# A change to a kernel

A Trainium2 kernel in raw Bass. Each change is traced through the code before it is run; then its result is given, and at the end why.

## The inputs

From the reference program:

~~~python
kernel_name = 'mk_xattn_ffn_d1_seqx_r4_c2f571'
~~~

The reference program's inputs, by name, type and shape:

~~~text
x: float32 [8, 512, 512]
ctx_2048: float32 [8, 64, 512]
itok_Sx4_0_63: int32 [512, 4]
L0_xattn_desc_router: float32 [64, 512]
L0_xattn_W_q: float32 [512, 512]
L0_xattn_b_q: float32 [512]
L0_ffn_Wg: float32 [8, 512]
L0_ffn_W1: float32 [1792, 512]
L0_ffn_W2: float32 [512, 1792]
L0_ffn_W3: float32 [1792, 512]
L0_ffn_A1: float32 [8, 32, 512]
L0_ffn_B1: float32 [8, 1792, 32]
L0_ffn_A2: float32 [8, 32, 1792]
L0_ffn_B2: float32 [8, 512, 32]
L0_ffn_A3: float32 [8, 32, 512]
L0_ffn_B3: float32 [8, 1792, 32]
~~~

## The kernel

This version passes the check below. Parts that the changes do not touch are left out, as marked.

~~~python
import concourse.bass as bass
from concourse import mybir
from contextlib import ExitStack
P = 128
B, S, H, F = 8, 512, 512, 1792
N, TOK = 64, 4
E, R = 8, 32
ER = E * R
KC = H // P
TT = S // P
FC = F // P
PAIRS = FC // 2
EPS = 1e-5
FAR = 3.0e38
SCALE = float(H) ** -0.5
MIXED = 1
FIRST_FINE = 4
SUB = S // 2
PURE = 2 * (FIRST_FINE - MIXED)
FINE = 2 * (B - FIRST_FINE)
HALF = E // 2
NCLASS = 8
WIDE = 3
# ... lines 24 to 30 stand in the diff
UPB, DNB, LORA = 2 * KC * P, H, 2 * 2 * P
RING = 5
f32 = mybir.dt.float32
f32r = mybir.dt.float32r
bf16 = mybir.dt.bfloat16
i32 = mybir.dt.int32
# ... lines 37 to 42 left out
def fine(b):
    return b >= FIRST_FINE
def pure(b):
    return MIXED <= b < FIRST_FINE
def half(u):
    return slice(u * SUB, (u + 1) * SUB)
HALVES = [(u, s) for u in range(2) for s in range(2)]
def up_loads(b):
    return 2 * len(HALVES) if fine(b) else len(HALVES)
def up_loads_at(b, n):
    return sum(PAIRS * up_loads(x) for x in range(1, b)) + n * up_loads(b)
# ... lines 54 to 60 stand in the diff
    return 4 * b
def gs_at(b):
    return sum(1 if fine(x) else 2 for x in range(b))
def a_tiles(b):
    return 0 if b == B else 2 if fine(b) else 4
def pair_tiles(b):
    return len(parts(b)) + TT
DP_AT = [4]
for _b in range(B):
    DP_AT.append(DP_AT[-1] + PAIRS * pair_tiles(_b) + a_tiles(_b + 1))
def dp_pair(b, g):
    return DP_AT[b] + g * pair_tiles(b) + (a_tiles(b + 1) if g == PAIRS - 1 else 0)
def dp_o(b, g, i):
    return dp_pair(b, g) + len(parts(b)) + i
def dp_a(b, t):
    return t if b == 0 else dp_pair(b - 1, PAIRS - 1) - a_tiles(b) + t
# ... lines 77 to 85 left out
def stands(c, u):
    return c >= 2 if u >= 3 else 1 <= c < FC - 1
# ... lines 88 to 92 left out
W_ORDER += [(made_in(c, u), u) for c in range(FC) for u in range(5) if stands(c, u)]
# ... lines 94 to 102 left out
for _c in range(FC):
    for _u in range(5):
        if stands(_c, _u):
            _same = [w_piece(c, u) for c in range(FC) for u in range(5)
                     if stands(c, u) and (u == 4) == (_u == 4) and w_piece(c, u) < w_piece(_c, _u)]
            W_FREE[_c, _u] = max(_same) + 1 if _same else 0
W_WIDTH = (H, H, LORA, H, ER)
def down_in(b, c):
    last = FC - 4 if late(b) else FC - 2
# ... lines 112 to 114 left out
def begun(b):
    return 1 <= b <= FIRST_FINE
def ending(b, g):
    return b == B - 1 and g == PAIRS - 1
EX = E + 1
WS = N + EX
GROUPS = ((0, 4), (4, 6), (6, 7), (7, 8))
POOLED = 2
GROUP_IN = {hi: g for g, (lo, hi) in enumerate(GROUPS[:-1])}
PAD = 8
def group_of(g):
    lo, hi = GROUPS[g]
    return lo * TT, (hi - lo) * TT
# ... lines 128 to 131 left out
def masked_units(b):
    if fine(b):
# ... lines 134 to 137 left out
def stack(m):
    return [slice(x * P // 2, (x + 1) * P // 2) for x in (m, 1 - m)]
# ... lines 140 to 144 left out
def frees_tile(b, n):
    return not pure(b) and last_of_tile(masked_units(b), n)
def lows_at(b, n):
    return sum(not frees_tile(x, i) for x in range(b + 1) for i in range(n + 1 if x == b else len(masked_units(x))))
def build(nc, io, out):
# ... lines 150 to 157 stand in the diff
        def sb(name, shape, dt=f32, at=ctx):
            return at.enter_context(nc.sbuf_tensor(name, shape, dt))
        def pair(name, shape, dt=f32):
            return [sb(f"{name}{j}", shape, dt) for j in range(2)]
        def sem(name):
            return ctx.enter_context(nc.semaphore(name))
        def bank(name):
            return ctx.enter_context(nc.psum_tensor(name, [P, 512], f32))
        ident = sb("ident", [P, P])
        A_sel = sb("A_sel", [P, 2, 2, KC, 2, P], f32r)
        B2_sel = sb("B2_sel", [P, 2, 2, H], f32r)
        upb, upl = [sb("upb0", [P, 2, 2, H], f32r)], [sb("upl0", [P, 2, 2, 2, P], f32r)]
        acc, tab = [sb("acc0", [P, TT, H])], pair("tab", [P, TT, TABLE])
        xn, xs = pair("xn", [P, H]), sb("xs", [P, KC, S])
# ... lines 172 to 178 left out
        up_nat = sb("up_nat", [P, UPB + LORA], at=natural)
        dn_nat = sb("dn_nat", [P, DNB + ER], at=natural)
        with ExitStack() as early:
            def fr(name, shape, dt=f32):
                return sb(name, shape, dt, early)
            desc_nat, wg_nat, bq_nat = fr("desc_nat", [N, H]), fr("wg_nat", [E, H]), fr("bq_nat", [KC, P])
            wq_nat, bq_col, bq_wide = fr("wq_nat", [P, KC, H]), fr("bq_col", [P, KC]), fr("bq_wide", [P, KC, P])
# ... lines 186 to 188 left out
            ctx_in = fr("ctx_in", [N, B, H])
# ... lines 190 to 192 left out
            row = [fr(f"row{r}", [P, TT, H]) for r in range(RING)]
            tbl = fr("tbl", [P, B * TT, TABLE])
            zeros = fr("zeros", [P, NCLASS * AREA // P * TABLE // 8])
            junk = [fr(f"junk{r}", [P, H]) for r in range(4)]
# ... lines 197 to 242 left out
        def up_tile(j, u, s):
            return (upm if u else upl)[j][:, s, :, :, :]
        def dn_base(b, g, j):
            if ending(b, g):
                return A_sel[:, 0, j, :, :, :].rearrange("p k s c -> p (k s c)").rearrange("p (s c) -> p s c", s=2)
            return dnb[j][:, :, :]
        def s_words(b, c):
            j = c % 2
            if ending(b, c // 2):
                return am_hi[:, 0, j, 1, :], am_lo[:, 0, j, 1, :]
            return s_hi[j][:, :], s_lo[j][:, :]
        def dn_tile(j, u, s):
            return (dnm if u else dnl)[j][:, s, :, :]
        upb.append(sb("upb1", [P, 2, 2, H], f32r))
        upl.append(sb("upl1", [P, 2, 2, 2, P], f32r))
        dnb, dnl = pair("dnb", [P, 2, DNB], f32r), pair("dnl", [P, 2, 2, P], f32r)
        xt_hi, xt_lo = sb("xt_hi", [P, KC, S], f32r), sb("xt_lo", [P, KC, S], f32r)
        am_hi, am_lo = sb("am_hi", [P, 2, 2, 2, S], f32r), sb("am_lo", [P, 2, 2, 2, S], f32r)
# ... lines 261 to 267 left out
        acc.append(sb("acc1", [P, TT, H]))
# ... lines 269 to 273 left out
        def dn_from(c):
            return row[1][:, :, :].rearrange("p i c -> p (i c)")[:, 0:DNB + ER] if c == 1 else dn_nat
# ... lines 276 to 306 left out
        ab_out = sem("ab_out")
        up_out = [sem(f"up_out{j}") for j in range(2)]
        dn_out = [sem(f"dn_out{j}") for j in range(2)]
        w1_in, w3_in = [sem(f"w1_in{j}") for j in range(2)], [sem(f"w3_in{j}") for j in range(2)]
        upl_in = [sem(f"upl_in{j}") for j in range(2)]
        dn_in = [sem(f"dn_in{j}") for j in range(2)]
        as_in, bs_in = sem("as_in"), sem("bs_in")
# ... lines 314 to 316 left out
        xst_ready, xst_done = sem("xst_ready"), sem("xst_done")
        selt_ready, selt_done = sem("selt_ready"), sem("selt_done")
        x1_out, cls_zero = sem("x1_out"), sem("cls_zero")
        spread_made, mask_made, mask_taken = sem("spread_made"), sem("mask_made"), sem("mask_taken")
        plan_consts, eix_done, class_step = sem("plan_consts"), sem("eix_done"), sem("class_step")
# ... lines 322 to 328 stand in the diff
        gate, p_done, q_done, s_done = sem("gate"), sem("p_done"), sem("q_done"), sem("s_done")
        ph, qh, sh, sl = sem("ph"), sem("qh"), sem("sh"), sem("sl")
        g_prod, g_done, gh, gl = sem("g_prod"), sem("g_done"), sem("gh"), sem("gl")
        y_out = sem("y_out")
        block = ctx.enter_context(nc.Block())
# ... lines 334 to 336 left out
        def _(sp):
# ... lines 338 to 344 left out
            def load_up_nat(c):
                rows, up_nat = slice(c * P, (c + 1) * P), up_from(c)
                for name, col in (("W1", 0), ("W3", H)):
                    sp.dma_start(up_nat[:, col:col + H], io[name][rows, :]).then_inc(up_one_in if c == 1 else up_nat_in, 16)
                for name, col in (("B1", 2 * H), ("B3", 2 * H + ER)):
                    sp.dma_start(up_nat[:, col:col + ER].rearrange("p (e r) -> p e r", e=E),
                                 io[name][:, rows, :].rearrange("e f r -> f e r")).then_inc(up_one_in if c == 1 else up_nat_in, 16)
            def load_dn_nat(c):
                rows, dn_nat = slice(c * P, (c + 1) * P), dn_from(c)
                sp.dma_start(dn_nat[:, 0:H].rearrange("p (k f) -> p k f", k=KC),
                             io["W2"][:, rows].rearrange("(k p) f -> p k f", p=P)).then_inc(dn_one_in if c == 1 else dn_nat_in, 16)
                sp.dma_start(dn_nat[:, H:H + ER].rearrange("p (a f) -> p a f", a=2),
                             io["A2"].rearrange("e r f -> (e r) f")[:, rows].rearrange("(a p) f -> p a f", p=P))\
                  .then_inc(dn_one_in if c == 1 else dn_nat_in, 16)
            def flat(t):
                return t.bitcast(f32)
            def store_up(c):
                j = c % 2
                sp.wait_ge(wlo, w_up_ready(c))
                sp.dma_start(upb_scr[c, :, :], flat(upb[j][:, :, :, :]).rearrange("p m s c -> p (m s c)"))\
# ... lines 365 to 389 stand in the diff
                    sp.wait_ge(idx_done, ready)
                    chosen[n] = sp.value_load(picks[0:1, n:n + 1], min_val=0, max_val=most)
                return chosen[n]
            def tile_of(b, u, s):
                return pick(s * PURE + 2 * (b - MIXED) + u, 3, 1)
            def window_of(b, u, s):
# ... lines 396 to 408 stand in the diff
                                 upb_scr[c, :, m * 2 * H:(m + 1) * 2 * H]).then_inc(done, 16)
            def load_up_lora(b, c):
# ... lines 411 to 421 stand in the diff
                load_up_base(b, c)
                load_up_lora(b, c)
# ... lines 424 to 450 stand in the diff
                        to = flat(B2_sel[:, u, :, :]).rearrange("p s c -> p (s c)")[s * P // 2:(s + 1) * P // 2, :]
                        src = b2_windows[bass.ds(window_of(b, u, s), 2), :, :].rearrange("o r x -> (o r) x")
                        sp.dma_start(to, src).then_inc(bs_in, 16)
            sp.dma_start(wq_nat[:, :, :], io["W_q"].rearrange("(k p) d -> p k d", p=P)).then_inc(wq_in, 16)
            for b in range(RING):
# ... lines 456 to 488 left out
            for c in range(FC):
                if c < FC - 1:
                    if 1 <= c < FC - 2:
# ... lines 492 to 501 left out
            for b in range(1, B):
                load_dn(b, 0)
                for c in range(FC):
                    if c + 2 < FC:
                        load_up(b, c + 2)
                    elif b < B - 1:
                        load_up_base(b + 1, c + 2 - FC)
                    if c == FC - 1:
                        load_dn(b, PAIRS - 1)
                    if c + 2 >= FC and b < B - 1:
                        load_up_lora(b + 1, c + 2 - FC)
                    if down_in(b, c) is not None:
# ... lines 514 to 521 stand in the diff
            def scatter_rows(g, some):
                first, n = group_of(g)
                pool.wait_ge(pos_done, g + 1)
                if g == 0:
                    pool.wait_ge(cls_zero, 128)
                for k in (first + i for i in some):
                    pool.indirect_dma_start(
                        out=cls_scr[:, :], out_offset=bass.IndirectOffsetOnAxis(ap=pos_u[:, k:k + 1], axis=0),
# ... lines 530 to 537 left out
            def classes(g):
                k, n = group_of(g)
                every = slice(k, k + n)
# ... lines 541 to 575 left out
                while d < n:
                    to = pf_p[0] if last is not pf_p[0] else pf_p[1]
                    step(pool.tensor_tensor(to[:, PAD:PAD + n, :], last[:, PAD:PAD + n, :],
                                            last[:, PAD - d:PAD + n - d, :], ALU.add))
                    last, d = to, 2 * d
# ... lines 581 to 594 left out
            def gather_tables(b):
# ... lines 596 to 599 left out
                for i in range(TT):
                    k = b * TT + i
                    pool.indirect_dma_start(
                        out=tab[b % 2][:, i, :], out_offset=None, in_=cls_scr[:, :],
                        in_offset=bass.IndirectOffsetOnAxis(ap=idx[:, k:k + 1], axis=0))\
                        .then_inc(tab_in if b else tab_first[i], 16)
            def gather_rows(b):
# ... lines 607 to 612 left out
                for i in range(TT):
# ... lines 614 to 617 left out
                    pool.indirect_dma_start(
                        out=acc[b % 2][:, i, :], out_offset=None, in_=x1_scr[:, :],
                        in_offset=bass.IndirectOffsetOnAxis(ap=ids[b % 2][:, i:i + 1], axis=0))\
# ... lines 621 to 623 left out
            def load_masks(b):
# ... lines 625 to 627 left out
                for s in range(2):
                    for x in range(2):
                        if fine(b):
                            src = hot_scr[b, C_PAIR + 2 * s:C_PAIR + 2 * s + 2, :]
                            pool.dma_start(mask[b % 2][x * P // 2:(x + 1) * P // 2, s, 0, :],
                                           src.unsqueeze(1).to_broadcast([2, R, S])).then_inc(mask_in, 16)
                        else:
                            src = hot_scr[b, s * E + x * HALF:s * E + (x + 1) * HALF, :]
                            pool.dma_start(mask[b % 2][:, s, x, :],
                                           src.unsqueeze(1).to_broadcast([HALF, R, S])).then_inc(mask_in, 16)
# ... lines 638 to 642 left out
            def load_rw(b):
                pool.wait_ge(rw_out, 16 * (b + 1))
                if b:
                    pool.wait_ge(gate, 2 * FC * b)
                for s in range(2):
                    pool.dma_start(rw[:, s, :], rw_scr[b, s, :].partition_broadcast(P)).then_inc(rw_in, 16)
            def scatter_out(b):
                pool.wait_ge(ids_done, b + 1)
                for i in range(TT):
                    pool.wait_ge(dp_free, dp_o(b, PAIRS - 1, i) + 1)
                    pool.indirect_dma_start(
                        out=out_rows, out_offset=bass.IndirectOffsetOnAxis(ap=ids[b % 2][:, i:i + 1], axis=0),
# ... lines 655 to 666 left out
            pool.memset(w_score[:, :, WS - 1:WS], 1.0 / H).then_inc(consts, 1)
# ... lines 668 to 696 left out
            pool.affine_select(out=spread[:, :, :], in_=spread[:, :, :], compare_op=ALU.is_ge, fill=0.0,
                               base=0, pattern=[[P, 4], [1, P]], channel_multiplier=-R).then_inc(spread_made, 1)
            pool.wait_ge(spread_made, 2)
            pool.affine_select(out=spread[:, :, :], in_=spread[:, :, :], compare_op=ALU.is_ge, fill=0.0,
                               base=R - 1, pattern=[[-P, 4], [-1, P]], channel_multiplier=R).then_inc(spread_made, 1)
# ... lines 702 to 715 left out
            for b in range(B):
                if b < B - 1:
                    if b + 1 in (MIXED, FIRST_FINE):
                        pool.wait_ge(idx_done, 4 if fine(b + 1) else 2)
# ... lines 720 to 727 left out
        def _(pe):
            def product(dst, operands, start):
                passes = []
                for x in operands:
                    if len(x) == 4:
                        lh, ll, rh, rl = x
                        passes += [(lh, rh), (lh, rl), (ll, rh)]
                    else:
                        passes += [x]
                for y, (lhs, rhs) in enumerate(passes):
                    mm = pe.matmul(dst, lhs, rhs, start=start and y == 0, stop=y == len(passes) - 1,
                                   skip_group_check=True)
                return mm
# ... lines 741 to 751 left out
            def scores(b):
                for x in range(2):
# ... lines 754 to 756 left out
                    c = slice(x * 2 * P, (x + 1) * 2 * P)
# ... lines 758 to 806 left out
            def ranks(g):
# ... lines 808 to 815 left out
                dst = rank_bank[g][:, P:P + n * NCLASS]
                pe.matmul(dst, tri[:, :], c3[g][:, PAD:PAD + n, :], start=True, stop=False)
                pe.matmul(dst, ones[:, :], m2[:, first:first + n, :], start=False, stop=True).then_inc(rank_ready, 1)
# ... lines 819 to 880 left out
            def piece(c, u, dst):
                if u == 2:
                    cols = [2 * H + m * ER + t * P for t in range(2) for m in range(2)]
                else:
                    at = H if u in (1, 4) else 0
                    cols = [at + q * P for q in range(W_WIDTH[u] // P)]
                src = up_from(c) if u < 3 else dn_from(c)
                for n, q in enumerate(cols):
                    mm = pe.transpose(dst[:, n * P:(n + 1) * P], src[:, q:q + P], ident[:, :])
# ... lines 890 to 916 left out
            def turn_rows(b, i, dst):
                pe.wait_ge(xr_done, TT * b + (i + 1))
                for k in range(KC):
                    mm = pe.transpose(dst[:, k * P:(k + 1) * P], xn[i % 2][:, k * P:(k + 1) * P], ident[:, :])
# ... lines 921 to 926 left out
                        pe.wait_ge(tab_first[i], 16)
                    mm = pe.transpose(fb[0:TABLE, i * P:(i + 1) * P], tab[b % 2][:, i, :], ident[:, :])
                mm.then_inc(selt_ready, 1)
            def base(j, m):
                return [(upb[j][:, m, 0, k * P:(k + 1) * P], upb[j][:, m, 1, k * P:(k + 1) * P],
# ... lines 932 to 945 stand in the diff
                if DP_FREE_AT[k]:
                    pe.wait_ge(dp_free, DP_FREE_AT[k])
                if k == DP_LATE + 2:
                    pe.wait_ge(wlo, w_piece(FC - 1, 3) + 1)
                return dp[dp_bank(k)]
            def a_tile(b, t):
                dst = dp_tile(dp_a(b, t))
                if fine(b):
                    pe.wait_ge(as_in, 16 * a_loads_at(b))
                    for u in range(2):
                        for k in range(KC):
                            if t == 0 and u == 0:
                                pe.wait_ge(xt_ready, b * KC + (k + 1))
                            mm = product(dst[:, half(u)], [(A_sel[:, u, t, k, 0, :], A_sel[:, u, t, k, 1, :],
# ... lines 960 to 963 left out
                for k in range(KC):
                    if t == 0:
                        pe.wait_ge(xt_ready, b * KC + (k + 1) if b else TT)
                    mm = product(dst[:, :], [(A_sel[:, x, m, k, 0, :], A_sel[:, x, m, k, 1, :], xt_hi[:, k, :],
                                              xt_lo[:, k, :])], k == 0)
                mm.then_inc(dp_ready, 1)
            def down_inputs(b, g):
                for j in range(2):
                    if b:
                        pe.wait_ge(dn_in[j], 16 * ((b - 1) * PAIRS + g + 1 + dn_loads_at(b, g + 1)))
                    else:
                        pe.wait_ge(wlo, w_dn_ready(2 * g + j))
                pe.wait_ge(sl, b * FC + 2 * g + 2)
            def down_g(b, g):
                k = dp_pair(b, g)
                for s, t in parts(b):
                    hi, lo = (q_hi, q_lo) if s else (p_hi, p_lo)
                    dst = dp_tile(k)
                    if b < MIXED:
                        mm = product(dst[:, :], [(dnl[j][:, t, 0, :], dnl[j][:, t, 1, :], hi[j][:, :], lo[j][:, :])
                                                 for j in range(2)], True)
                    else:
                        for u in range(2):
                            c = half(u)
                            if fine(b):
                                ops = [(dn_tile(j, u, s)[:, 0, :], x[:, c]) for j in range(2) for x in (hi[j], lo[j])]
                            else:
                                ops = [(dn_tile(j, u, s)[:, 0, :], dn_tile(j, u, s)[:, 1, :], hi[j][:, c], lo[j][:, c])
                                       for j in range(2)]
                            mm = product(dst[:, c], ops, True)
                    mm.then_inc(dp_ready, 1)
                    k += 1
            def down_o(b, g, i):
                dst = dp_tile(dp_o(b, g, i))
                c = slice(i * P, (i + 1) * P)
                ops = []
                for j in range(2):
                    (hi, lo), w = s_words(b, 2 * g + j), dn_base(b, g, j)
                    ops.append((hi[:, c], lo[:, c], w[:, 0, :], w[:, 1, :]))
                return product(dst[:, :], ops, True)
            def finish_o(b, i):
                c = slice(i * P, (i + 1) * P)
                dst = dp[dp_bank(dp_o(b, PAIRS - 1, i))]
                words = [(0, i // 2)] if fine(b) else [(t, t) for t in range(2)]
                product(dst[:, :], [(p_hi[x][:, c], p_lo[x][:, c], B2_sel[:, t, 0, :], B2_sel[:, t, 1, :])
# ... lines 1009 to 1032 left out
            def x1_base(b, c):
                n, j = b * FC + c, c % 2
                if b:
                    pe.wait_ge(w1_in[j], 16 * ((b - 1) * PAIRS + c // 2 + 1))
# ... lines 1037 to 1040 left out
                product(xA[:, :], base(j, 0), True).then_inc(x1base, 1)
            def chunk(b, c):
                n, j = b * FC + c, c % 2
                loads = (b - 1) * PAIRS + c // 2 + 1
# ... lines 1045 to 1051 left out
                product(xB[:, :], base(j, 1), True).then_inc(x3base, 1)
                weights_at(b, c, 1)
                if c == FC - 1 and late(b):
                    down_inputs(b, PAIRS - 2)
                    down_g(b, PAIRS - 2)
                    if b < B - 1:
                        down_os(b, PAIRS - 2)
                if c == 0 and pure(b):
# ... lines 1060 to 1065 stand in the diff
                lora(b, j, 0, 0, xA).then_inc(x1a, 1)
                lora(b, j, 0, 1, xA2).then_inc(x1b, 1)
                weights_at(b, c, 2)
                prepare_next(b + 1, c)
                pe.wait_ge(seed3, n + 1)
                lora(b, j, 1, 0, xB).then_inc(x3a, 1)
# ... lines 1072 to 1074 left out
                elif (b, c) == (B - 1, FC - 1):
                    down_os(b, PAIRS - 2)
# ... lines 1077 to 1092 left out
            for b in range(B):
                for c in range(FC):
# ... lines 1095 to 1098 left out
                down_inputs(b, PAIRS - 1)
                down_g(b, PAIRS - 1)
                for i in range(3):
                    down_o(b, PAIRS - 1, i)
# ... lines 1103 to 1105 left out
                if fine(b):
# ... lines 1107 to 1109 left out
                down_o(b, PAIRS - 1, 3)
                finish_o(b, 3)
        @block.scalar
        def _(act):
            squared, logs = [0], [0]
            def squares(src, out):
# ... lines 1116 to 1118 left out
                act.activation(junk[n % 4][:, :], src, ACT.Square, accum_out=out).then_inc(sq, 1)
# ... lines 1120 to 1134 left out
            def take_rows(b, some):
                if b:
                    act.wait_ge(sct_ready, b)
                for i in some:
                    act.wait_ge(rows_ready, TT * b + (i + 1))
                    act.activation(xs_f[:, :, i * P:(i + 1) * P], pt[i][:, :].rearrange("p (k t) -> p k t", k=KC),
                                   ACT.Copy).then_inc(rows_done, 1)
            def take_scores(b):
# ... lines 1143 to 1145 left out
                act.activation(sc_t[:, :], p_sc[:, :], ACT.Copy).then_inc(sct_done, 1)
# ... lines 1147 to 1149 left out
            def take_weights(b):
# ... lines 1151 to 1153 left out
                act.activation(wd_t[:, :], p_wd[0:N, :], ACT.Copy).then_inc(wdt_done, 1)
# ... lines 1155 to 1162 left out
            for k in range(KC):
                act.wait_ge(ctx_ready, k + 1)
                act.activation(ctx_t[:, k, :], pt[k][:, :], ACT.Copy).then_inc(ctx_done, 1)
# ... lines 1166 to 1191 left out
            for u in range(4):
                x, m = u // 2, u % 2
                act.wait_ge(small_t, u + 1)
                act.activation(A_sel[:, x, m, :, 0, :], small_bank[u][:, :].rearrange("p (k c) -> p k c", k=KC),
                               ACT.Copy).then_inc(small_hi, 1)
            for x in range(2):
                act.wait_ge(small_t, 5 + x)
                act.activation(B2_sel[:, x, 0, :], small_bank[x][:, :], ACT.Copy).then_inc(small_hi, 1)
            def piece_hi(n, c, u, src):
# ... lines 1201 to 1212 stand in the diff
                    dst, s = dnl[j][:, :, 0, :], src[:, 0:ER].rearrange("p (t c) -> p t c", t=2)
                act.activation(dst, s, ACT.Copy).then_inc(whi, 1)
            def weights_at(b, c, u):
                if b == 0 and stands(c, u):
                    piece_hi(w_piece(c, u), c + 1 if u < 3 else c, u, w_bank(u))
            def normal_row(b, i):
                if b == 0:
                    act.wait_ge(got_first[i], 16)
                elif i == 0:
                    act.wait_ge(got, 16 * TT * b)
                    if pure(b - 1):
                        act.wait_ge(am_low, lows_at(b - 1, len(masked_units(b - 1)) - 1))
# ... lines 1225 to 1229 left out
                act.activation(xn[i % 2][:, :], acc[b % 2][:, i, :], ACT.Identity, bias=t[:, i, C_NB:C_NB + 1],
                               scale=t[:, i, C_RS:C_RS + 1]).then_inc(xr_done, 1)
            def take_turned(b, i, src):
# ... lines 1233 to 1235 left out
                act.activation(xs[:, :, i * P:(i + 1) * P], src[:, :].rearrange("p (k t) -> p k t", k=KC), ACT.Copy)\
                   .then_inc(xst_done, 1)
            def take_table(b):
# ... lines 1239 to 1244 left out
                act.activation(hot_t[:, :], fb[0:TABLE, :], ACT.Copy).then_inc(selt_done, 1)
                act.activation(sel_t[:, :], fb[0:TABLE, :], ACT.Copy).then_inc(selt_done, 1)
            def xt_split(b):
                for k in range(KC):
                    act.activation(xt_hi[:, k, :], xs[:, k, :], ACT.Copy).then_inc(xt_hi_done, 1)
            def masked_hi(b):
# ... lines 1251 to 1258 stand in the diff
                n, j = b * FC + c, c % 2
                g = c // 2 - 1
                act.wait_ge(p_done, n + 1)
                if j == 0 and (g >= 0 or b):
                    act.wait_ge(dp_ready, dp_o(b, g, 0) if g >= 0 else DP_AT[b])
                act.activation(p_hi[j][:, :], gate0[j][:, :], ACT.Copy).then_inc(ph, 1)
                act.wait_ge(q_done, n + 1)
                act.activation(q_hi[j][:, :], gate1[j][:, :], ACT.Copy).then_inc(qh, 1)
# ... lines 1267 to 1271 left out
                act.activation(s_words(b, c)[0], s_raw[:, :], ACT.Copy).then_inc(sh, 1)
# ... lines 1273 to 1284 left out
            def chunk(b, c):
                n, j = b * FC + c, c % 2
# ... lines 1287 to 1289 left out
                act.activation(xA2[:, :], xA[:, :], ACT.Copy).then_inc(seed1, 1)
# ... lines 1291 to 1294 left out
                act.activation(xB2[:, :], xB[:, :], ACT.Copy).then_inc(seed3, 1)
                weights_at(b, c, 1)
                if c == FC - 1:
# ... lines 1298 to 1309 left out
                if c != FC - 2 or not late(b):
# ... lines 1311 to 1319 left out
            for i in range(TT):
                act.wait_ge(xst_ready, i + 1)
                act.activation(xt_hi[:, :, i * P:(i + 1) * P], turn_bank[i][:, :].rearrange("p (k t) -> p k t", k=KC),
                               ACT.Copy).then_inc(xst_done, 1)
# ... lines 1324 to 1326 left out
            for b in range(B):
                for c in range(FC):
# ... lines 1329 to 1331 left out
                for x in range(1 if fine(b) else 2):
                    act.wait_ge(g_done, gs_at(b) + (x + 1))
                    act.activation(p_hi[x][:, :], g_acc[:, 0, x, :], ACT.Copy).then_inc(gh, 1)
        @block.vector
        def _(v):
# ... lines 1337 to 1354 left out
            def variance(b, mean, ssq, vv, nt, at, ve):
                link(v.scalar_tensor_tensor(nt[:, b, :], mean, -1.0, mean, ALU.mult, ALU.mult))
                v.wait_ge(sq, at)
                link(v.scalar_tensor_tensor(vv[:, b, :], ssq[:, b, :], 1.0 / H, nt[:, b, :], ALU.mult, ALU.add))
# ... lines 1359 to 1427 left out
            def classes(g):
                k, n = group_of(g)
                every = slice(k, k + n)
# ... lines 1431 to 1457 left out
                while d < n:
                    to = pf[0] if last is not pf[0] else pf[1]
                    link(v.tensor_tensor(to[:, PAD:PAD + n, :], last[:, PAD:PAD + n, :],
                                         last[:, PAD - d:PAD + n - d, :], ALU.add))
                    last, d = to, 2 * d
# ... lines 1463 to 1472 left out
            def slot_weights(g):
                k, n = group_of(g)
                every = slice(k, k + n)
# ... lines 1476 to 1497 left out
            def running(src, n, dst, limit=None):
                t = part[:, 0:n, 0:n]
                link(v.tensor_tensor(t, wide(src.unsqueeze(1), [P, n, n]), upto[:, 0:n, 0:n], ALU.mult))
                link(v.tensor_reduce(dst[:, 1:n + 1], t, axis=AXIS.X, op=ALU.add))
                if limit is not None:
                    link(v.tensor_scalar(dst[:, 1:n + 1], dst[:, 1:n + 1], float(limit), None, ALU.min))
# ... lines 1504 to 1507 left out
            def piece_rows(n, k):
                at = at_tile[:, 0:n]
                link(v.tensor_tensor(past[:, 0:n, :], wide(at.unsqueeze(2), [P, n, NCLASS]),
# ... lines 1511 to 1514 left out
                link(v.tensor_tensor(moved[:, 0:n], moved[:, 0:n], at, ALU.add))
                v.tensor_copy(idx[:, k:k + n], moved[:, 0:n]).then_inc(idx_done, 1)
            def plan():
# ... lines 1518 to 1536 left out
                for w, (lo, hi) in enumerate(((0, 2), (2, 6), (6, 8))):
                    ins = v.tensor_scalar(pure8[:, lo:hi], before8[:, lo:hi], end3[:, w:w + 1], -1.0, ALU.subtract, ALU.mult)
# ... lines 1539 to 1552 left out
            def plan_fine():
# ... lines 1554 to 1556 left out
                piece_rows(FINE_TILES, FIRST_FINE * TT)
# ... lines 1558 to 1580 left out
            v.scalar_tensor_tensor(w_score[:, :, 0:N + E], wide(p_wd[:, 0:N + E].unsqueeze(1), [P, KC, N + E]), -1.0 / H,
# ... lines 1582 to 1609 left out
            def small_lo_part(u):
                v.wait_ge(small_hi, u + 1)
                if u < 4:
                    at = (slice(None), u // 2, u % 2)
                    h, lo = A_sel[at + (slice(None), 0)], A_sel[at + (slice(None), 1)]
                    src = small_bank[u][:, :].rearrange("p (k c) -> p k c", k=KC)
                else:
                    h, lo, src = B2_sel[:, u - 4, 0, :], B2_sel[:, u - 4, 1, :], small_bank[u - 4][:, :]
                v.tensor_tensor(lo, src, h.bitcast(f32), ALU.subtract).then_inc(small_lo, 1)
            def piece_lo(n, c, u, src):
                v.wait_ge(whi, n + 1)
                j = c % 2
                if u < 2:
# ... lines 1623 to 1631 stand in the diff
                    h, lo = dnl[j][:, :, 0, :], dnl[j][:, :, 1, :]
                    s = src[:, 0:ER].rearrange("p (t c) -> p t c", t=2)
                v.tensor_tensor(lo, s, h.bitcast(f32), ALU.subtract).then_inc(wlo, 1)
            def weights_at(b, c, u):
                if b == 0 and stands(c, u):
                    piece_lo(w_piece(c, u), c + 1 if u < 3 else c, u, w_bank(u))
            def take_ids(b):
                v.wait_ge(tab_in, 16 * TT * b)
                if b >= 2:
                    v.wait_ge(y_out, 16 * TT * (b - 1))
                v.tensor_copy(ids[b % 2][:, :], tab[b % 2][:, :, C_ID]).then_inc(ids_done, 1)
            def xt_low(b, k):
                v.wait_ge(xt_hi_done, (b - 1) * KC + (k + 1))
# ... lines 1645 to 1658 stand in the diff
                def low(n):
                    t, m, s, x = units[n]
                    at = (slice(None), m, s, x)
                    v.wait_ge(amh, UNIT_AT[b] + n + 1)
                    v.tensor_tensor(am_lo[at], xn[n % 2][:, :], am_hi[at].bitcast(f32), ALU.subtract)\
                     .then_inc(dp_free if frees_tile(b, n) else am_low, 1)
                if b:
                    v.wait_ge(mask_in, 16 * masks_at(b))
                if fine(b):
                    masked_fine(b)
                    return
                for n, (t, m, s, x) in enumerate(units):
                    src = dp[dp_bank(dp_a(b, t))]
# ... lines 1672 to 1680 left out
                    elif n >= 2:
                        v.wait_ge(am_low, lows_at(b, n - 2))
                    if pure(b):
                        link(v.tensor_tensor(xn[n % 2][:, :], src[:, :], mask[b % 2][:, s, 1, :], ALU.mult))
                        if s == 1:
                            v.sem_inc(dp_free, 1)
                        v.tensor_tensor(xn[n % 2][:, :], xn[n % 2][:, :], xs[:, 2 * m + s, :], ALU.add).then_inc(am_raw, 1)
                    else:
                        v.tensor_tensor(xn[n % 2][:, :], src[:, :], mask[b % 2][:, s, x, :], ALU.mult)\
                         .then_inc(am_raw, 1)
# ... lines 1691 to 1705 left out
            def out_add(b, g, i):
                k = dp_o(b, g, i)
                v.wait_ge(dp_ready, k + 1)
                to = acc[b % 2][:, i, :]
                v.tensor_tensor(to, dp[dp_bank(k)][:, :], to, ALU.add).then_inc(dp_free, 1)
            def lows(b, c):
                n, j = b * FC + c, c % 2
# ... lines 1713 to 1719 left out
                hi, lo = s_words(b, c)
                v.tensor_tensor(lo, s_raw[:, :], hi.bitcast(f32), ALU.subtract).then_inc(sl, 1)
            def chunk(b, c):
                n, j = b * FC + c, c % 2
                weights_at(b, c, 0)
                weights_at(b, c, 1)
                if c == FC - 1:
# ... lines 1727 to 1729 left out
                    if late(b):
                        g_adds(b, PAIRS - 2)
# ... lines 1732 to 1734 left out
                    if late(b):
                        if b < B - 1:
                            for i in range(TT):
                                out_add(b, PAIRS - 2, i)
# ... lines 1739 to 1760 left out
                if (b, c) == (B - 1, FC - 1):
                    out_add(b, PAIRS - 2, 0)
                if c != FC - 2 or not late(b):
                    lows(b, c)
                if (b, c) == (B - 1, FC - 1):
                    for i in range(1, TT):
                        out_add(b, PAIRS - 2, i)
# ... lines 1768 to 1782 left out
            for i in range(TT):
                v.wait_ge(xst_done, i + 1)
                at = (slice(None), slice(None), slice(i * P, (i + 1) * P))
                v.tensor_tensor(xt_lo[at], turn_bank[i][:, :].rearrange("p (k t) -> p k t", k=KC),
                                xt_hi[at].bitcast(f32), ALU.subtract).then_inc(xt_ready, 1)
# ... lines 1788 to 1791 left out
            for b in range(B):
                for c in range(FC):
# ... lines 1794 to 1796 left out
                g_adds(b, PAIRS - 1)
                if b:
                    v.wait_ge(mask_in, 16 * masks_at(b))
                v.wait_ge(dp_free, dp_o(b, PAIRS - 1, 0))
                if fine(b):
                    for s in range(2):
                        for x in range(2):
                            src, to = slice(x * P // 2, (x + 1) * P // 2), slice(s * P // 2, (s + 1) * P // 2)
                            v.tensor_tensor(g_acc[to, int(x != s), 1, :], g_acc[src, s, 0, :], mask[b % 2][src, s, 0, :],
# ... lines 1806 to 1812 left out
                if fine(b):
# ... lines 1814 to 1818 left out
                for x in range(1 if fine(b) else 2):
# ... lines 1820 to 1822 left out
                for i in range(TT):
                    out_add(b, PAIRS - 1, i)
# ... lines 1825 to 1828 left out
def kernel(**inputs):
# ... lines 1830 to 1839 left out
    out = nc.dram_tensor("out_0", (B, S, H), _mybir.dt.float32, kind="ExternalOutput").ap()
# ... lines 1841 to 1843 left out
~~~

## The check

Each version is built for the chip and then run in the instruction-level simulator with its race detector on. The run must end, and the outputs must be finite and agree with the reference within bounds. A version can fail by a data race, a semaphore race, a deadlock, NaN or inf, wrong values, a read of memory that it has not written, or a refusal by the build. The simulator fills memory that was never written with NaN and refuses most reads of bytes that still belong to an earlier tile.

## Change 1, to the kernel above

~~~diff
--- before.py
+++ after.py
@@ -24,7 +24,11 @@
 AREA = B * S
 PURE_TILES, FINE_TILES = PURE * SUB // P, FINE * SUB // P
 SLOT_WIN = ((0, 1, 0, 0, 2, 2, 10, 11), (2, 3, 10, 12, 10, 12, 12, 13))
-WIN, WRAP = 10 * R, (HALF + 1) * R
+PITCH = 10
+WIN, WRAP = PITCH * R, (HALF + 1) * R
+PARTS = [(q, slice(q * R, (q + 2) * R), slice(0, 2 * R)) for q in range(3)]
+PARTS += [(3, slice(3 * R, 4 * R), slice(0, R)), (3, slice(0, R), slice(R, 2 * R))]
+A_STORES, DN_STORES, UP_STORES = 4 * len(PARTS), 2 + 2 * len(PARTS), 3
 C_HOT, C_PAIR = 0, 2 * E
 C_RW, C_RS, C_NB, C_ID = 2 * E + 4, 2 * E + 6, 2 * E + 7, 2 * E + 8
 TABLE = 32
@@ -54,7 +58,7 @@
 def dn_loads_at(b, n):
     return len(HALVES) * ((b - 1) * PAIRS + n)
 def a_loads_at(b):
-    return 2 * len(HALVES) * (b - FIRST_FINE + 1)
+    return len(HALVES) * (b - FIRST_FINE + 1)
 def b2_loads_at(b):
     return len(HALVES) * (b - FIRST_FINE + 1)
 def masks_at(b):
@@ -150,8 +154,9 @@
     def dram(name, shape, dt=f32):
         return nc.dram_tensor(name, shape, dt, kind="Internal").ap()
     upb_scr, upl_scr = dram("upb_scr", (FC, P, 2 * UPB)), dram("upl_scr", (FC, 2 * WIN, 2 * 2 * P))
-    dnb_scr, dnl_scr = dram("dnb_scr", (FC, P, 2 * DNB)), dram("dnl_scr", (FC, P, 2 * WIN + P))
-    a_scr, b2_scr = dram("a_scr", (P, 2 * KC * 2, 2 * WIN)), dram("b2_scr", (2 * WIN, 2 * H))
+    dnb_scr, dnl_scr = dram("dnb_scr", (FC, P, 2 * DNB)), dram("dnl_scr", (FC, 2, P, 2 * P))
+    dnw_scr = dram("dnw_scr", (FC, 2 * PITCH, P, 2, 2 * R))
+    a_scr, b2_scr = dram("a_scr", (2 * PITCH, P, 2 * KC, 2, 2 * R)), dram("b2_scr", (2 * WIN, 2 * H))
     cls_scr, x1_scr = dram("cls_scr", (NCLASS * AREA, TABLE)), dram("x1_scr", (AREA, H))
     hot_scr, rw_scr = dram("hot_scr", (B, C_RW, S), bf16), dram("rw_scr", (B, 2, S))
     with ExitStack() as ctx:
@@ -322,7 +327,7 @@
         hot_out, rw_out, mask_in, rw_in = sem("hot_out"), sem("rw_out"), sem("mask_in"), sem("rw_in")
         xt_hi_done, xt_ready = sem("xt_hi_done"), sem("xt_ready")
         dp_ready, dp_free = sem("dp_ready"), sem("dp_free")
-        am_raw, amh, am_low = sem("am_raw"), sem("amh"), sem("am_low")
+        am_raw, amh, am_low, am_two = sem("am_raw"), sem("amh"), sem("am_low"), sem("am_two")
         x1base, x3base, seed1, seed3 = sem("x1base"), sem("x3base"), sem("seed1"), sem("seed3")
         x1a, x1b, x3a, x3b = sem("x1a"), sem("x1b"), sem("x3a"), sem("x3b")
         silu0, silu1 = sem("silu0"), sem("silu1")
@@ -365,25 +370,28 @@
                   .then_inc(up_out[j], 16)
                 rows = upl_scr[c, :, :].rearrange("(t p) x -> p t x", t=2)
                 for to, at in ((slice(0, P), slice(0, P)), (slice(P, WRAP), slice(0, WRAP - P))):
-                    sp.dma_start(rows[to, :, :], flat(upl[j][at, :, :, :, :]).rearrange("p t m s c -> p t (m s c)"))\
+                    sp.dma_start(rows[to, :, :], flat(upl[j][at, :, :, :, :]).rearrange("p t s m c -> p t (s m c)"))\
                       .then_inc(up_out[j], 16)
             def store_dn(c):
                 j = c % 2
                 sp.wait_ge(wlo, w_dn_ready(c))
                 sp.dma_start(dnb_scr[c, :, :].rearrange("p (s c) -> p s c", s=2), flat(dnb[j][:, :, :]))\
                   .then_inc(dn_out[j], 16)
-                cols = dnl_scr[c, :, 0:2 * WIN].rearrange("p (a x) -> p a x", a=4)
-                for to, at in ((slice(0, P), slice(0, P)), (slice(P, WRAP), slice(0, WRAP - P))):
-                    sp.dma_start(cols[:, :, to], flat(dnl[j][:, :, :, at]).rearrange("p t s c -> p (t s) c"))\
-                      .then_inc(dn_out[j], 16)
-            def store_small():
+                sp.dma_start(dnl_scr[c, :, :, :].rearrange("t p x -> p t x"),
+                             flat(dnl[j][:, :, :, :]).rearrange("p t s c -> p t (s c)")).then_inc(dn_out[j], 16)
                 for t in range(2):
-                    a = flat(A_sel[:, t, :, :, :, :]).rearrange("p m k s c -> p (m k s) c")
+                    for q, at, to in PARTS:
+                        sp.dma_start(dnw_scr[c, t * PITCH + q, :, :, to], flat(dnl[j][:, t, :, at])).then_inc(dn_out[j], 16)
+            def store_small(n):
+                if n < A_STORES:
+                    t, m, (q, at, to) = n // (2 * len(PARTS)), n // len(PARTS) % 2, PARTS[n % len(PARTS)]
+                    sp.dma_start(a_scr[t * PITCH + q, :, :, m, to],
+                                 flat(A_sel[:, t, m, :, :, at]).rearrange("p k s c -> p (k s) c")).then_inc(ab_out, 16)
+                else:
+                    t = n - A_STORES
                     b2 = flat(B2_sel[:, t, :, :]).rearrange("p s c -> p (s c)")
-                    for to, at in ((slice(t * WIN, t * WIN + P), slice(0, P)),
-                                   (slice(t * WIN + P, t * WIN + WRAP), slice(0, WRAP - P))):
-                        sp.dma_start(a_scr[:, :, to], a[:, :, at]).then_inc(ab_out, 16)
-                        sp.dma_start(b2_scr[to, :], b2[at, :]).then_inc(ab_out, 16)
+                    sp.dma_start(b2_scr[t * WIN:t * WIN + P, :], b2).then_inc(ab_out, 16)
+                    sp.dma_start(b2_scr[t * WIN + P:t * WIN + WRAP, :], b2[0:WRAP - P, :]).then_inc(ab_out, 16)
             chosen = {}
             def pick(n, ready, most):
                 if n not in chosen:
@@ -396,13 +404,10 @@
                 return pick(2 * PURE + s * FINE + 2 * (b - FIRST_FINE) + u, 5, SLOT_WIN[s][-1])
             up_whole = upl_scr.rearrange("c (t p) x -> c t p x", t=2)
             up_windows = upl_scr.rearrange("c (o r) x -> c o r x", r=R)
-            dn_whole = dnl_scr[:, :, 0:2 * WIN].rearrange("c p (t s x) -> c t p s x", t=2, s=2)
-            dn_windows = dnl_scr.rearrange("c p (o r) -> c p o r", r=R)
-            a_windows = a_scr.rearrange("p x (o r) -> p x o r", r=R)
             b2_windows = b2_scr.rearrange("(o r) x -> o r x", r=R)
             def load_up_base(b, c):
                 j, before = c % 2, b * FC + c - 1
-                sp.wait_ge(up_out[j], 48 * PAIRS)
+                sp.wait_ge(up_out[j], 16 * UP_STORES * PAIRS)
                 for m, (free, done) in enumerate(((x1base, w1_in[j]), (x3base, w3_in[j]))):
                     sp.wait_ge(free, before)
                     sp.dma_start(flat(upb[j][:, m, :, :]).rearrange("p s c -> p (s c)"),
@@ -411,11 +416,12 @@
                 j = c % 2
                 sp.wait_ge(x3b, b * FC + c - 1)
                 for u, s in HALVES:
-                    to = flat(up_tile(j, u, s)).rearrange("p m s f -> p (m s f)")
+                    to = flat(up_tile(j, u, s)).rearrange("p s m f -> p (s m f)")
                     if fine(b):
                         src = up_windows[c, bass.ds(window_of(b, u, s), 2), :, :].rearrange("o r x -> (o r) x")
                         for w in range(2):
-                            sp.dma_start(to[w * P // 2:(w + 1) * P // 2, :], src).then_inc(upl_in[j], 16)
+                            sp.dma_start(to[w * P // 2:(w + 1) * P // 2, 0:2 * P], src[:, w * 2 * P:(w + 1) * 2 * P])\
+                              .then_inc(upl_in[j], 16)
                     else:
                         sp.dma_start(to, up_whole[c, tile_of(b, u, s), 0:P, :]).then_inc(upl_in[j], 16)
             def load_up(b, c):
@@ -424,27 +430,24 @@
             def load_dn(b, g):
                 sp.wait_ge(dp_ready, dp_o(b, g - 1, 0 if ending(b, g) else TT) if g else DP_AT[b])
                 for j in range(2):
-                    sp.wait_ge(dn_out[j], 48 * PAIRS)
+                    sp.wait_ge(dn_out[j], 16 * DN_STORES * PAIRS)
                     sp.dma_start(flat(dn_base(b, g, j)), dnb_scr[2 * g + j, :, :].rearrange("p (s c) -> p s c", s=2))\
                       .then_inc(dn_in[j], 16)
                     for u, s in HALVES:
-                        to = flat(dn_tile(j, u, s))
+                        to = flat(dn_tile(j, u, s)).rearrange("p s c -> p (s c)")
                         if fine(b):
-                            src = dn_windows[2 * g + j, :, bass.ds(window_of(b, u, s), 10), :]
-                            src = src.rearrange("p o r -> p (o r)").rearrange("p (s x) -> p s x", s=2)[:, :, 0:2 * R]
-                            sp.dma_start(to[:, 0, :].rearrange("p (s x) -> p s x", s=2), src).then_inc(dn_in[j], 16)
+                            src = dnw_scr[2 * g + j, window_of(b, u, s), :, :, :].rearrange("p s r -> p (s r)")
+                            sp.dma_start(to[:, 0:P], src).then_inc(dn_in[j], 16)
                         else:
-                            sp.dma_start(to, dn_whole[2 * g + j, tile_of(b, u, s), :, :, 0:P]).then_inc(dn_in[j], 16)
+                            sp.dma_start(to, dnl_scr[2 * g + j, tile_of(b, u, s), :, :]).then_inc(dn_in[j], 16)
             def load_selected(b):
                 if fine(b + 1) and b + 1 < B:
-                    sp.wait_ge(ab_out, 128)
+                    sp.wait_ge(ab_out, 16 * (A_STORES + 4))
                     sp.wait_ge(dp_ready, dp_a_last(b) + 1)
                     for u, s in HALVES:
-                        to = flat(A_sel[:, u, s, :, :, :]).rearrange("p k s c -> p (k s) c")
-                        for m in range(2):
-                            src = a_windows[:, m * 2 * KC:(m + 1) * 2 * KC, bass.ds(window_of(b + 1, u, s), 2), :]
-                            sp.dma_start(to[:, :, m * P // 2:(m + 1) * P // 2], src.rearrange("p x o r -> p x (o r)"))\
-                              .then_inc(as_in, 16)
+                        sp.dma_start(flat(A_sel[:, u, s, :, :, :]).rearrange("p k s c -> p (k s c)"),
+                                     a_scr[window_of(b + 1, u, s), :, :, :, :].rearrange("p x m r -> p (x m r)"))\
+                          .then_inc(as_in, 16)
                 if fine(b):
                     sp.wait_ge(dp_ready, DP_AT[b])
                     for u, s in HALVES:
@@ -514,8 +517,8 @@
                         load_dn(b, c // 2)
                     if c == 5:
                         load_selected(b)
-                        if b == 1:
-                            store_small()
+                    if (b - 1) * FC + c < A_STORES + 2:
+                        store_small((b - 1) * FC + c)
             sp.wait_ge(bs_in, 16 * b2_loads_at(B - 1))
         @block.gpsimd
         def _(pool):
@@ -932,14 +935,14 @@
                          xt_hi[:, k, :], xt_lo[:, k, :]) for k in range(KC)]
             def lora(b, j, m, s, dst):
                 if b < MIXED:
-                    return product(dst[:, :], [(upl[j][:, t, m, 0, :], upl[j][:, t, m, 1, :], am_hi[:, m, s, t, :],
+                    return product(dst[:, :], [(upl[j][:, t, 0, m, :], upl[j][:, t, 1, m, :], am_hi[:, m, s, t, :],
                                                 am_lo[:, m, s, t, :]) for t in range(2)], False)
                 for u in range(2):
                     w, c = up_tile(j, u, s), half(u)
                     if fine(b):
-                        ops = [(w[:, m, x, :], am_hi[:, m, s, 0, c]) for x in range(2)]
+                        ops = [(w[:, 0, m, :], x[:, m, s, 0, c]) for x in (am_hi, am_lo)]
                     else:
-                        ops = [(w[:, m, 0, :], w[:, m, 1, :], am_hi[:, m, s, 0, c], am_lo[:, m, s, 0, c])]
+                        ops = [(w[:, 0, m, :], w[:, 1, m, :], am_hi[:, m, s, 0, c], am_lo[:, m, s, 0, c])]
                     mm = product(dst[:, c], ops, False)
                 return mm
             def dp_tile(k):
@@ -1060,6 +1063,8 @@
                     pe.wait_ge(am_low, lows_at(b, len(masked_units(b)) - 1))
                 elif c == 0:
                     pe.wait_ge(dp_free, dp_a_last(b) + 1)
+                    if fine(b):
+                        pe.wait_ge(am_two, 4 * (b - FIRST_FINE + 1))
                 if b:
                     pe.wait_ge(upl_in[j], 16 * up_loads_at(b, c // 2 + 1))
                 pe.wait_ge(seed1, n + 1)
@@ -1201,12 +1206,12 @@
                 act.wait_ge(wt_ready, n + 1)
                 j = c % 2
                 if c >= 2:
-                    act.wait_ge(up_out[j] if u < 3 else dn_out[j], 48 * (c // 2))
+                    act.wait_ge(up_out[j] if u < 3 else dn_out[j], 16 * (UP_STORES if u < 3 else DN_STORES) * (c // 2))
                 if u < 2:
                     dst, s = upb[j][:, u, 0, :], src[:, 0:H]
                 elif u == 2:
-                    dst = upl[j][:, :, :, 0, :].rearrange("p t m c -> p (t m) c")
-                    s = src[:, :].rearrange("p (x c) -> p x c", c=P)
+                    dst = upl[j][:, :, 0, :, :]
+                    s = src[:, :].rearrange("p (t m c) -> p t m c", t=2, m=2)
                 elif u == 3:
                     dst, s = dnb[j][:, 0, :], src[:, 0:DNB]
                 else:
@@ -1251,8 +1256,9 @@
                 for n, (t, m, s, x) in enumerate(masked_units(b)):
                     act.wait_ge(am_raw, UNIT_AT[b] + n + 1)
                     if fine(b):
-                        rows = stack(m)[0]
+                        rows, again = stack(m)
                         act.activation(am_hi[rows, m, s, 0, :], xn[t % 2][rows, :], ACT.Copy).then_inc(amh, 1)
+                        act.activation(am_hi[again, m, s, 0, :], xn[t % 2][rows, :], ACT.Copy).then_inc(am_two, 1)
                         continue
                     act.activation(am_hi[:, m, s, x, :], xn[n % 2][:, :], ACT.Copy).then_inc(amh, 1)
             def highs(b, c):
@@ -1623,9 +1629,8 @@
                     t, s = upb[j][:, u, :, :], src[:, 0:H]
                     h, lo = t[:, 0, :], t[:, 1, :]
                 elif u == 2:
-                    h = upl[j][:, :, :, 0, :].rearrange("p t m c -> p (t m) c")
-                    lo = upl[j][:, :, :, 1, :].rearrange("p t m c -> p (t m) c")
-                    s = src[:, :].rearrange("p (x c) -> p x c", c=P)
+                    h, lo = upl[j][:, :, 0, :, :], upl[j][:, :, 1, :, :]
+                    s = src[:, :].rearrange("p (t m c) -> p t m c", t=2, m=2)
                 elif u == 3:
                     h, lo, s = dnb[j][:, 0, :], dnb[j][:, 1, :], src[:, 0:DNB]
                 else:
@@ -1645,14 +1650,16 @@
                 v.tensor_tensor(xt_lo[:, k, :], xs[:, k, :], xt_hi[:, k, :].bitcast(f32), ALU.subtract)\
                  .then_inc(xt_ready, 1)
             def masked_fine(b):
+                if b == FIRST_FINE:
+                    v.memset(am_lo[P // 2:P, :, :, 0, :], 0.0)
                 for s in range(2):
                     v.wait_ge(dp_ready, dp_a(b, s) + 1)
                     v.tensor_tensor(xn[s][:, :], dp[dp_bank(dp_a(b, s))][:, :], mask[b % 2][:, s, 0, :], ALU.mult)\
                      .then_inc(am_raw, 2)
                     for m in range(2):
-                        hi, lo = stack(m)
+                        hi = stack(m)[0]
                         v.wait_ge(amh, UNIT_AT[b] + 2 * s + m + 1)
-                        v.tensor_tensor(am_hi[lo, m, s, 0, :], xn[s][hi, :], am_hi[hi, m, s, 0, :].bitcast(f32),
+                        v.tensor_tensor(am_lo[0:P // 2, m, s, 0, :], xn[s][hi, :], am_hi[hi, m, s, 0, :].bitcast(f32),
                                         ALU.subtract).then_inc(dp_free if m else am_low, 1)
             def masked(b):
                 units = masked_units(b)
~~~

### Trace

1. Hunks in order.
- Constants: `PITCH`, `PARTS` (5 entries), `A_STORES` = 20, `DN_STORES` = 12, `UP_STORES` = 3.
- `a_loads_at` is halved.
- DRAM: `dnl_scr` and `a_scr` are reshaped and `dnw_scr` is new.
- Semaphore `am_two` is added.
- `store_up`, `store_dn` and `store_small` get new layouts, and the last two new counts.
- Loads of `upl`, `dnl` and `A_sel` follow those layouts.
- The call of `store_small` is spread over c.
- `lora` uses index order (s, m), and the fine case reads `am_hi` and `am_lo`.
- PE gains a wait on `am_two`.
- ACT and DVE: `piece_hi` and `piece_lo` take the new order, `masked_hi` makes a second copy, and `masked_fine` gets a memset and writes `am_lo`.

2. `upl` order. The tile is [P,2,2,2,P] and its dims are now t, s, m, c. ACT writes `upl[j][:, :, 0, :, :]` from a bank viewed as (t m c). PE's `cols` iterates t, then m, so the order matches. DVE writes index 1. `lora` for b = 0 reads `upl[j][:, t, 0, m, :]`, hi, and `[:, t, 1, m, :]`, lo. The store writes "p t (s m c)", 512 words per row, equal to 2*2*P. The pure load views its target as "p (s m f)", the same 512. Every reader and writer printed uses the new order.

3. Fine up load. Does each half get what the product needs? `src` is [64, 512]. For w = 0, columns 0:256 (hi, both m) go to rows 0:64. For w = 1, columns 256:512 (lo) go to rows 64:128. So `w[:, 0, m, :]` is [hi; lo]. With `am_hi` as [hi; hi] and `am_lo` as [lo; 0], the two passes give hi·hi + lo·hi + hi·lo. This equals the three-pass `product`; only lo·lo is dropped relative to the old form. There are eight DMAs per chunk, and `up_loads` still returns 2*4 = 8.

4. `am_hi` and `am_lo` contents. `stack(0)` gives rows 0:64 then 64:128, and `stack(1)` the reverse. ACT copies `xn[t % 2][rows]` to `rows`, then to `again`, so both halves hold hi of that m. DVE writes `am_lo[0:P // 2, m, s, 0, :]` from `xn[s][hi]` minus `am_hi[hi]`, both inputs starting in the same quadrant, 0 or 64. The output start differs from the inputs' for m = 1, which the Trainium skill's hang rule does not count, since it concerns two SBUF inputs in different quadrants. ACT and DVE touch disjoint rows of `am_hi` here. Rows 64:128 of `am_lo` come from the memset. `s_words` in the ending uses `am_lo[:, 0, j, 1, :]`, index 1, so the zeros at index 0 survive to b = 7.

5. Is the memset ordered against PE's reads of `am_lo` at b = 3? It precedes `v.wait_ge(dp_ready, dp_a(b, s) + 1)`, so that wait does not protect it. The call site of `masked(4)` is left out. The tile numbering puts the a tiles of b+1 before the last `down_g` of b, and DVE consumes tiles in that order, so `masked(4)` belongs ahead of `g_adds(3, PAIRS-1)` and after the chunk loop. Before that, `lows(3, 13)` writes `sl` from words that need the gates of chunk 41+14, hence the finished `xB` and `xB2`. PE's last `lora` of b = 3 is the one that completes `xB2`. The exact gate waits are among the left-out lines; what is printed (`ph`, `qh`, `p_done`, `q_done` chain) makes the memset follow the last read.
   Correction to the number: the chunk index is n = 3*14+13 = 55, so the gates concerned are those of n = 55.

6. Is the memset visible to PE at b = 4? PE waits `dp_free >= dp_a_last(b) + 1`. That increment is attached to a DVE subtract several instructions later. The Trainium skill describes VectorE as strict FIFO, and the subtracts in between wait on semaphores from PE and ACT. The memset has finished.

7. `am_two`. There are four units per fine b, one increment each, and PE waits 4, 8, 12, 16 for b = 4 to 7. ACT issues all four without needing anything from the waiting PE chunk. The wait sits under `elif c == 0`, which a fine b takes since `pure(b)` is false. WAR on the `again` rows: ACT waits `am_raw`, which follows `dp_ready` for the a tile, exactly as for `rows`. ACT's extra read of `xn` ends before ACT's own later `normal_row`, and DVE's next write of `xn[s]` follows PE a tiles that come after the `am_two` wait. Nothing is open.

8. `dnl` and `dnw`. `store_dn` issues 1 + 1 + 2*5 = 12 DMAs, and `load_dn` waits 16*12*7 = 1344 per j; ACT waits 192*(c//2). For c = 2 that is 192, the stores of c = 0; for c = 12 it is 1152, six stores on j = 0. A full total is always awaited, so no partial sum can satisfy it. Up stores are 1 + 2 = 3, waits 48 as before.
   Contents: q = 0..2 takes columns 32q to 32q+64; q = 3 takes 96:128 then 0:32. The old layout gave a window of two consecutive adapters with wrap, the same set. Window t*10+q reaches at most 13, and all of 0..3 and 10..13 are written. The load "p (s r)" gives [hi 64 | lo 64] into the first 128 columns, matching the old `to[:, 0, :]`. The pure load takes [P, 256] from `dnl_scr[c, t]`, stored as (s c). A register as a plain index already occurs in `up_whole[c, tile_of(b, u, s), 0:P, :]`.

9. `A_sel`. `a_scr[w, p, (k s), m, r]` loads as (x m r) = 8*2*64 = 1024 words, equal to KC*2*P. Columns m*64 onward land as before. Stores: n = 0 gives t 0, m 0, q 0; n = 13 gives t 1, m 0, second q = 3 piece's neighbour, `PARTS[3]`; n = 19 gives t 1, m 1, `PARTS[4]`. For FC = 14, b = 1 covers 0..13 and b = 2, c = 0..7 covers 14..21. `ab_out` totals 20 + 4 = 24 DMAs, 384, and the wait is 384 at b = 3. Loads: four per b, `a_loads_at(4)` = 4.

10. Do the earlier stores read finished `A_sel`? The old call was at c = 5, now c = 0 of b = 1. `load_dn(1, 0)` has just waited `dp_ready >= DP_AT[1]`, which includes the a tiles of b = 1 and all of b = 0, whose matmuls read `A_sel` and `B2_sel`. Nothing overwrites either before `load_selected(3)`, which waits `ab_out`; the `B2_sel` loads come later still on SP.

11. Legality. The new DVE and ACT patterns have at most three free dims, and tensor_tensor takes 3-D patterns. The memset writes 4-byte elements of an f32r tile in SBUF; the Trainium skill does not say anything against that. SBUF does not grow.

12. Weighing. No step yields a fault. The riskiest new access is the memset of `am_lo`, which no adjacent wait guards; it is closed on the earlier side by the gate chain before `lows(b, c)` and on the later side by `pe.wait_ge(dp_free, dp_a_last(b) + 1)`. Residual risk is its unseen call site and the f32r memset. The forecast is a pass.

Verdict before the run: it passes the check (chance of passing: 82 in 100).

### Result

The version was refused by the build.

~~~text
AssertionError: memset: ap has dtype dt.float32r, which MEMSET cannot write (the compiler back end fails NEFF generation with NCC_IXCG864, an ISA check); memset a float32 bitcast of the access pattern instead, ap.bitcast(dt.float32), which fills it with the constant's float32 bits (a float32r matmul truncates the low 12 mantissa bits of whatever the tile holds)
  line 1341, in build: @block.vector
  line 1803, in _: masked(b + 1)
  line 1675, in masked: masked_fine(b)
  line 1654, in masked_fine: v.memset(am_lo[P // 2:P, :, :, 0, :], 0.0)
~~~

## Trying a fix

The build refuses `v.memset(am_lo[P // 2:P, :, :, 0, :], 0.0)`, the line the change adds to `masked_fine`: `am_lo` is created with dtype `f32r`, and the message says that MEMSET cannot write dt.float32r (NCC_IXCG864). The traceback reaches it through `masked(b + 1)` and `masked_fine(b)`, so the refusal comes before anything runs. Step 11 of the trace called the f32r memset legal, and step 12 left it as a residual risk. The zeros themselves are needed: rows 64 to 127 of index 0 are the second half of [lo; 0] in the fine `lora`. A repair can write the same bytes through a float32 view, as the message proposes and as the subtractions already read `am_hi` with `.bitcast(f32)`. Zero has no low mantissa bits to lose. No other printed memset targets an f32r tile.

~~~diff
--- before.py
+++ after.py
@@ -1652,5 +1652,5 @@
             def masked_fine(b):
                 if b == FIRST_FINE:
-                    v.memset(am_lo[P // 2:P, :, :, 0, :], 0.0)
+                    v.memset(am_lo[P // 2:P, :, :, 0, :].bitcast(f32), 0.0)
                 for s in range(2):
                     v.wait_ge(dp_ready, dp_a(b, s) + 1)
~~~

The float32 view keeps the addresses, shape and value, so the refusal should go and no space or semaphore count changes. What the refusal may have hidden remains: the simulator may reject float32-written bytes as matmul input, or the race detector may find the memset, which carries no increment and no adjacent wait, unordered against earlier PE reads. The later subtractions' increments come after it on the same engine. A pass is more likely than not. Chance of passing: 64 in 100.

The patched version passed the check.

The run confirms that the float32 view removes the refusal and that the check finds no second fault behind it; the patched version was not run on a chip. The patch cures the fault, adds no order and gives up nothing of the change. "No other printed memset targets an f32r tile" rests on a left-out allocation, that of `w_score`; that the unchanged kernel builds bears it out.

## Why change 1 failed

The message supplies the rule: a MEMSET may not write float32r, whatever the value. Printed `tensor_tensor` and `activation` lines do write f32r tiles, as in `xt_lo[at]`, so the limit belongs to the instruction and not to the tile. Before the change, `am_lo` was filled in the printed lines only by such subtractions, so the rule was never met there.

The trace in hindsight. Step 11 went wrong. It reached the deciding operand, "The memset writes 4-byte elements of an f32r tile in SBUF", and let element size stand in for dtype legality. Finding nothing against the access was taken as permission. Step 12 then named the f32r memset as residual risk and still forecast a pass. The one memset printed before the change, on `w_score`, is of a tile whose allocation is left out, so no printed line set a precedent for a memset into f32r. Printed f32r writes are activations and `tensor_tensor`, and the DMAs go through `flat`, which bitcasts to f32.

Step 5 rested the order of the memset after PE's last reads on lines that are not printed; the patched version keeps that order, and its run showed no race. Step 4's "ACT and DVE touch disjoint rows of `am_hi` here" is true only of ACT's second copy, to `again`: DVE reads the rows that the first copy writes, and the wait on `amh` orders that read. The DMA counts recounted (12, 20, 24, 384, 1344) hold.

To carry over. When a change adds a memset, check the dtype of the access pattern it writes, which is that of the tile's allocation unless a bitcast changes it: the builder refuses a MEMSET whose pattern is float32r, though `tensor_tensor` and `activation` may write such a tile. A memset of any constant can go through a float32 bitcast; by the message, a float32r matmul then truncates the low 12 mantissa bits, which costs zero nothing.
